# A change to a kernel

A Trainium2 kernel in raw Bass. Each change is traced through the code before it is run; then its result is given, and at the end why.

## The inputs

From the reference program:

~~~python
kernel_name = 'mk_adj_preln_d4_adj_r2_5a9217'
~~~

The reference program's inputs, by name, type and shape:

~~~text
x: float32 [2048, 128]
adj: float32 [2048, 2048]
L0_gnn_weight: float32 [128, 128]
L0_gnn_att_weight: float32 [4, 64]
L2_gnn_W: float32 [3, 128, 128]
L3_gnn_W: float32 [128, 128]
L3_gnn_a: float32 [1, 256]
~~~

## The kernel

This version passes the check below. Parts that the changes do not touch are left out, as marked.

~~~python
import math
import concourse.bass as bass
from concourse import mybir
from contextlib import ExitStack
F32 = mybir.dt.float32
F32R = mybir.dt.float32r
I32 = mybir.dt.int32
BF16 = mybir.dt.bfloat16
U32 = mybir.dt.uint32
ALU = mybir.AluOpType
ACT = mybir.ActivationFunctionType
AX_X = mybir.AxisListType.X
P = 128
N = 2048
T = N // P
D = 128
H = 4
F = D // H
F1 = F + 1
HALF = N // 2
HT = T // 2
GT = 4
NG = T // GT
# ... lines 24 to 26 left out
WC = H * F1 + H
WP = D + 2 * H
PG = -(-T // 3)
CHUNKS = ((0, 6), (6, 13), (13, 16))
HP = P // 2
JW = CHUNKS[2][0]
NC = len(CHUNKS)
# ... lines 34 to 60 left out
def gnn_stack(nc, x, adj, w0, att0, w2, w3, a3, out):
    ctx = ExitStack()
    with ctx:
        def at(name, kb, shape, dt=F32):
            return nc.alloc_sbuf_tensor_at(name, shape, dt, offset=int((kb + LOW) * KB))
        def sem(name):
            return ctx.enter_context(nc.semaphore(name))
        A = at("A", 0, [P, T, N], BF16)
# ... lines 69 to 72 left out
        WH = WX[:, :, 0:H * F1].rearrange("p t (h f) -> p t h f", f=F1)
        B = 144.5
# ... lines 75 to 85 left out
        whc = [at(f"whc_{e}", B + 2.25 * e, [P, T, F1]) for e in range(2)]
        oT = [at(f"oT_{e}", B + 5 + 4 * e, [F1, HALF]) for e in range(2)]
# ... lines 88 to 93 left out
        O = at("O", B + 57, [P, T, H, F1])
        pmcol, p2col, c2col = (at(name, B + 65.5 + 0.25 * k, [P, H, T]) for k, name in enumerate(("pmcol", "p2col", "c2col")))
        Oc = at("Oc", 136, [P, T, H, F1])
        slots = at("slots", B + 48, [P, T, T])
        G = [at(f"G_{b}", B + 4 * b, [P, T, P], BF16) for b in range(2)]
        zc = [at(f"zc_{b}", B + 8 + 6 * b, [P, NC, H, P]) for b in range(4)]
        wc = [at(f"wc_{b}", B + 32 + 1.75 * b, [P, NC, WC]) for b in range(4)]
        ATc = [at(f"ATc_{b}", B + 39 + 1.5 * b, [P, NC, P]) for b in range(2)]
        rows = [at(f"rows_{b}", B + 44 + 2 * b, [P, H * P]) for b in range(2)]
# ... lines 103 to 224 left out
        var = const("var", [P, T])
        power = const("power", [P, T])
        rstd = const("rstd", [P, T])
# ... lines 228 to 238 left out
        wsum = const("wsum", [P, H, F1])
# ... lines 240 to 258 left out
        var_ready = sem("var_ready")
        rstd_ready = sem("rstd_ready")
# ... lines 261 to 279 left out
        some_ready = sem("some_ready")
# ... lines 281 to 286 left out
        gathered = sem("gathered")
        w_copied = sem("w_copied")
        e_copied = sem("e_copied")
# ... lines 290 to 293 left out
        rows_loaded = [sem(f"rows_loaded{b}") for b in range(2)]
        zc_zero = sem("zc_zero")
        keys_ready = sem("keys_ready")
        near_ready = sem("near_ready")
        ind_ready = sem("ind_ready")
        tri_ready = sem("tri_ready")
        cn_copied = sem("cn_copied")
        prefix_bank = sem("prefix_bank")
        perm_ready = sem("perm_ready")
        perm_bank = sem("perm_bank")
        lh_ready = sem("lh_ready")
        idx_ready = sem("idx_ready")
        lo_bank = sem("lo_bank")
        lo_turned = sem("lo_turned")
        lo_stored = sem("lo_stored")
        oh_loaded = sem("oh_loaded")
        oh_ready = sem("oh_ready")
        at_stored = sem("at_stored")
        at_gathered = [sem(f"at_gathered{b}") for b in range(2)]
        r_bank = sem("r_bank")
        rs_ready = sem("rs_ready")
        es_ready = sem("es_ready")
        coef_ready = sem("coef_ready")
        line_ready = sem("line_ready")
        line_used = sem("line_used")
        f_ready = sem("f_ready")
        wl_ready = sem("wl_ready")
        side_ready = sem("side_ready")
        scaled_ready = sem("scaled_ready")
        clamped_ready = sem("clamped_ready")
        turn3 = sem("turn3")
        aT_ready = sem("aT_ready")
# ... lines 326 to 331 stand in the diff
        qt_ready = sem("qt_ready")
        w3_ready = sem("w3_ready")
        ln_ready = sem("ln_ready")
        ext_ready = sem("ext_ready")
        ext_bank = sem("ext_bank")
        guard_ready = sem("guard_ready")
        cur_ready = sem("cur_ready")
        uv_ready = sem("uv_ready")
        uv_free = sem("uv_free")
        p_ready = sem("p_ready")
        p_free = sem("p_free")
        oT_ready = sem("oT_ready")
        o_turned = sem("o_turned")
        o_kept = sem("o_kept")
        pieces_ready = sem("pieces_ready")
        ar_even = sem("ar_even")
        ar_odd = sem("ar_odd")
        mm_bank = sem("mm_bank")
        mm_copied = sem("mm_copied")
        shift_ready = sem("shift_ready")
        h1_ready = sem("h1_ready")
        acc_used = sem("acc_used")
        atr_ready = sem("atr_ready")
        xw_cur = sem("xw_cur")
        z_ready = sem("z_ready")
        den_ready = sem("den_ready")
        lo_ready = sem("lo_ready")
        num_bank = sem("num_bank")
        num_free = sem("num_free")
        dT_ready = sem("dT_ready")
        rec_ready = sem("rec_ready")
        att_ready = sem("att_ready")
        att_free = sem("att_free")
        u_bank = sem("u_bank")
        uT_ready = sem("uT_ready")
        u_turned = sem("u_turned")
        un_ready = sem("un_ready")
        pmax = sem("pmax")
        rec_seq = sem("rec_seq")
        act_seq = sem("act_seq")
        leaky_ready = sem("leaky_ready")
        dmax = sem("dmax")
        x_final = sem("x_final")
# ... lines 375 to 381 stand in the diff
            engine.sem_inc(passed, 1)
        def choose(engine, layer, by_slots, over_all):
            first = layer == 0
            engine.wait_ge(choice, 2 if first else 3)
            flag = engine.alloc_register(f"dense_{layer}_" + str(engine.engine).split(".")[-1])
            engine.reg_load(flag, (dense if first else dense3)[0:1, 0:1])
            with engine.If_ne(flag, 0):
                over_all()
            with engine.Else():
                by_slots()
        def sweep(engine, tile_step):
            for it in range(2):
                tile_step(it, it)
            with engine.Fori(1, HT - 1) as g:
                for b in range(2):
                    tile_step(2 * g + b, b)
            for it in range(T - 2, T):
                tile_step(it, it % 2)
        def within(it, ahead):
            return not isinstance(it, int) or 0 <= it + ahead < T
        def rounds(engine, lead, follow):
            lead(0, 0)
            for it in range(2):
                lead(it + 1, it + 1)
                follow(it, it)
            with engine.Fori(0, T // 4 - 1) as g:
                for k in range(2, 6):
                    lead(4 * g + k + 1, (k + 1) % 4)
                    follow(4 * g + k, k % 4)
            lead(T - 1, 3)
            follow(T - 2, 2)
            follow(T - 1, 3)
        def steps(engine, lead, follow, turn=None):
            lead(0, 0, 0)
            for half in range(2):
                s0 = T * half
                with engine.Fori(0, HT - 1) as g:
                    for b in range(2):
                        lead(s0 + 2 * g + b + 1, 2 * g + b + 1, (b + 1) % 2)
                        follow(s0 + 2 * g + b, 2 * g + b, b, half)
                lead(s0 + T - 1, T - 1, 1)
                follow(s0 + T - 2, T - 2, 0, half)
                if half == 0:
                    if turn is not None:
                        turn()
                    lead(T, 0, 0)
                follow(s0 + T - 1, T - 1, 1, half)
        block = ctx.enter_context(nc.Block())
        @block.sync
        def _(sp):
            sp.dma_start(X[:, :, :], x.rearrange("(t p) f -> p t f", p=P)).then_inc(x_loaded, 16)
            def load(it, b):
                sp.dma_start(a32[b][:, :], adj[bass.ds(it * P, P), :]).then_inc(a_loaded[b], 16)
            for b in range(4):
                load(b, b)
            with sp.Fori(1, NG) as g:
                for b in range(4):
                    sp.wait_ge(a_ready, 4 * g + b - 3)
                    load(4 * g + b, b)
            sp.wait_ge(tau_turned, 1)
            sp.dma_start(tau[:, :], tauT[:, :]).then_inc(tau_stored, 16)
            sp.wait_ge(tau_stored, 16)
            def store_rows(jt):
                sp.dma_start(at_rows[P * jt:P * jt + P, :], AT[:, jt, :]).then_inc(at_stored, 16)
            def by_slots():
# ... lines 447 to 452 stand in the diff
            def over_all():
                for jt in range(T):
                    store_rows(jt)
            for grp in range(2):
                sp.wait_ge(at_copied[grp], T + 2)
            choose(sp, 0, by_slots, over_all)
            sp.wait_ge(lo_turned, 1)
            sp.dma_start(lo_rows[:, :], loT[:, :]).then_inc(lo_stored, 16)
            sp.wait_ge(lo_stored, 16)
            sp.dma_start(OH[:, :, :].rearrange("p c q -> p (c q)"), lo_rows.rearrange("c q -> (c q)").partition_broadcast(P)
                         ).then_inc(oh_loaded, 16)
            outT = out.rearrange("(t p) f -> p t f", p=P)
            for q in range(NG):
                ts = slice(GT * q, GT * q + GT)
                sp.wait_ge(x_final, q + 1)
                sp.dma_start(outT[:, ts, :], X[:, ts, :]).then_inc(stored, 16)
            sp.wait_ge(stored, 16 * NG)
        @block.gpsimd
        def _(pool):
            for free, count in CREDIT.items():
                pool.sem_inc(free, count)
            nc.gpsimd.memset(ones[:, :], 1.0).then_inc(const_ready, 1)
            nc.gpsimd.memset(zeros[:, :], 0.0).then_inc(const_ready, 1)
            nc.gpsimd.memset(power[:, :], -0.5).then_inc(const_ready, 1)
            nc.gpsimd.memset(WH[:, :, :, F:F1], 1.0).then_inc(const_ready, 1)
            nc.gpsimd.memset(onesb[:, :], 1.0).then_inc(const_ready, 1)
            nc.gpsimd.memset(halfb[:, :], 0.5).then_inc(const_ready, 1)
            pool.wait_ge(const_ready, 6)
            nc.gpsimd.affine_select(out=ident[:, :], in_=ones[:, :], compare_op=ALU.is_equal, fill=0.0, base=0,
                                    pattern=[[-1, P]], channel_multiplier=1).then_inc(const_ready, 1)
            pool.wait_ge(const_ready, 7)
            nc.gpsimd.tensor_copy(identb[:, :], ident[:, :]).then_inc(const_ready, 1)
            def rstd_of(layer):
                for q in range(NG):
                    ts = slice(GT * q, GT * q + GT)
                    pool.wait_ge(var_ready, NG * layer + q + 1)
                    nc.gpsimd.tensor_tensor(rstd[:, ts], var[:, ts], power[:, ts], ALU.pow).then_inc(rstd_ready, 1)
            def diagonal(dst, col, n):
# ... lines 491 to 494 left out
                nc.gpsimd.tensor_tensor(dst[:, :].rearrange("p (t q) -> p t q", q=P),
                                        ident[:, :].unsqueeze(1).to_broadcast([P, 4, P]),
                                        col.unsqueeze(2).to_broadcast([P, 4, P]), ALU.mult).then_inc(diag_ready, 1)
            nc.gpsimd.iota(thr[:, :], [[P, T]], base=1, channel_multiplier=0, allow_small_or_imprecise_dtypes=True).then_inc(keys_ready, 1)
            nc.gpsimd.iota(trow[:, :], [[1, T]], base=0, channel_multiplier=0, allow_small_or_imprecise_dtypes=True).then_inc(keys_ready, 1)
            nc.gpsimd.iota(hrow[:, :], [[1, T]], base=1, channel_multiplier=0, allow_small_or_imprecise_dtypes=True).then_inc(keys_ready, 1)
            nc.gpsimd.iota(pidx[:, :], [[0, 1]], base=0, channel_multiplier=1, allow_small_or_imprecise_dtypes=True).then_inc(keys_ready, 1)
            nc.gpsimd.iota(krow[:, :], [[1, KM]], base=0, channel_multiplier=0, allow_small_or_imprecise_dtypes=True).then_inc(keys_ready, 1)
            for k in range(KM):
                nc.gpsimd.memset(lim[:, k:k + 1], float(P * sum(c > k for c in KCAP))).then_inc(keys_ready, 1)
            nc.gpsimd.affine_select(out=tri2[:, :], in_=onesb[:, :], compare_op=ALU.is_ge, fill=0.0, base=0,
                                    pattern=[[1, P]], channel_multiplier=-1).then_inc(tri_ready, 1)
            rstd_of(0)
            pool.wait_ge(logits_ready, 1)
            pool.wait_ge(exp0_ready, 3)
            nc.gpsimd.affine_select(out=tri[:, :], in_=onesb[:, :], compare_op=ALU.is_ge, fill=0.0, base=0,
                                    pattern=[[1, P]], channel_multiplier=-1).then_inc(pieces0_ready, 1)
            count = 1
            for q in range(4):
                ts = slice(4 * q, 4 * q + 4)
                nc.gpsimd.tensor_tensor(rest0[:, :, 0:H * F1].rearrange("p t (h f) -> p t h f", f=F1), WH[:, ts, :, :],
                                        vcol[:, ts, :].unsqueeze(3).to_broadcast([P, 4, H, F1]),
                                        ALU.mult).then_inc(pieces0_ready, 1)
                nc.gpsimd.tensor_copy(rest0[:, :, H * F1:WC], WX[:, ts, H * F1:WC]).then_inc(pieces0_ready, 1)
                count += 2
                pool.wait_ge(pieces0_ready, count)
                for k, (dst, x0, x1) in enumerate((
                        (whp[:, ts, 0, :], rest0[:, :, :], None),
                        (rest0[:, :, :], rest0[:, :, :], whp[:, ts, 0, :]),
                        (whp[:, ts, 1, :], rest0[:, :, :], None),
                        (whp[:, ts, 2, :], rest0[:, :, :], whp[:, ts, 1, :]))):
                    if x1 is None:
                        step = nc.gpsimd.tensor_copy(dst, x0)
                    else:
                        step = nc.gpsimd.tensor_tensor(dst, x0, x1, ALU.subtract)
# ... lines 530 to 535 stand in the diff
                pool.wait_ge(guard_ready, 5)
                pool.wait_ge(bc_copied, 16)
                with pool.Fori(0, 2) as g:
                    for e in range(2):
                        h = 2 * g + e
                        pool.wait_ge(oT_ready, 4 * g + 2 * e + 2)
                        nc.gpsimd.tensor_copy(whc[e][:, :, :], WH[:, :, bass.ds(h, 1), :].rearrange("p t o f -> p t (o f)")).then_inc(cur_ready, 1)
                        nc.gpsimd.tensor_copy(cc[e][:, :], c1col[:, bass.ds(h, 1), :].rearrange("p o t -> p (o t)")).then_inc(cur_ready, 1)
                        nc.gpsimd.tensor_copy(cc2[e][:, :], c2col[:, bass.ds(h, 1), :].rearrange("p o t -> p (o t)")).then_inc(cur_ready, 1)
                        for half in range(2):
                            for k in range(4):
                                col = (pmcol, p2col)[k // 2]
                                t0 = HT * half + 4 * (k % 2)
# ... lines 549 to 568 stand in the diff
            for t in (0, 2):
                even_tile(t, T)
            rstd_group(2, NG - 1)
            pool.wait_ge(h_ready, 3 * NG)
            even_tile(4, T + 1)
            for t in range(6, T, 2):
                even_tile(t, T + t - 3)
            for t in range(0, T, 2):
                even_tile(t, 2 * T + t - 3)
                if t in (2 * GT, 3 * GT):
                    rstd_group(3, t // GT - 2)
                    pool.wait_ge(h_ready, 3 * NG + t // GT - 1)
            rstd_group(3, NG - 2)
            rstd_group(3, NG - 1)
            def over_all3():
                n0 = 48
                pool.wait_ge(logits_ready, 2)
                pool.wait_ge(rs_ready, 1)
                pool.wait_ge(qt_ready, NG)
                pool.wait_ge(bc_bank, n0)
                pool.wait_ge(bc_copied, n0)
                for k in range(8):
                    diagonal(diag3[k % 2], (c3, r3)[k // 4][:, 4 * (k % 4):4 * (k % 4) + 4], n0 + k)
                pool.wait_ge(bc_bank, n0 + 8)
                pool.wait_ge(bc_copied, n0 + 8)
                def z_step(jt, s=None):
                    for q in range(2):
                        if s is not None:
                            pool.wait_ge(lo_ready, 2 * s + q + 1)
                            if not isinstance(s, int):
                                apart(pool)
                        nc.gpsimd.tensor_tensor(zb[q][:, :, :],
                                                cB3[:, bass.ds(jt * P, P)].unsqueeze(1).to_broadcast([P, HT, P]),
                                                r3[:, HT * q:HT * q + HT].unsqueeze(2).to_broadcast([P, HT, P]),
                                                ALU.add).then_inc(z_ready, 1)
                def lo_step(s, jt, b):
                    for q in range(2):
                        pool.wait_ge(den_ready, 2 * s + q + 1)
                        qs = slice(HT * q, HT * q + HT)
# ... lines 608 to 640 left out
        def _(act):
# ... lines 642 to 668 left out
            for it in range(4, T):
                second_half(it - 3)
                convert(it)
                if it == 9:
                    act.wait_ge(guard_ready, 1)
                    nc.scalar.activation(qcol[:, :, :], qcol[:, :, :], ACT.Exp, scale=-0.8).then_inc(exp0_ready, 1)
                    nc.scalar.activation(vcol[:, :, :], WX[:, :, H * F1:WC], ACT.Exp, scale=0.2).then_inc(exp0_ready, 1)
                    act.wait_ge(exp0_ready, 2)
                    nc.scalar.activation(WX[:, :, H * F1:WC], WX[:, :, H * F1:WC], ACT.Exp, scale=0.8).then_inc(exp0_ready, 1)
            for it in range(T - 3, T):
                second_half(it)
            def over_all():
# ... lines 681 to 683 left out
                    nc.scalar.copy(cB[n // 4][:, (n % 4) * BANK:(n % 4 + 1) * BANK], bank[4 + n % 2][:, :]).then_inc(bc_copied, 1)
                with act.Fori(0, 2) as g:
                    for e in range(2):
                        for half in range(2):
                            u = 4 * g + 2 * e + half
                            for k in range(4):
                                n = 16 + 4 * u + k
                                lo = HALF * half + BANK * (k % 2)
                                act.wait_ge(bc_bank, n + 1)
                                nc.scalar.copy((pmB, p2B)[k // 2][:, lo:lo + BANK], bank[4 + k % 2][:, :]).then_inc(bc_copied, 1)
                            act.wait_ge(bc_copied, 16 + 4 * u + 4)
                            act.wait_ge(cur_ready, 6 * g + 3 * e + 3)
                            hs = slice(HALF * half, HALF * half + HALF)
                            for jt in range(T):
                                act.wait_ge(uv_free, T * u + jt + 1)
                                nc.scalar.activation(ub[jt % 2][:, :], pmB[:, hs], ACT.Exp, bias=cc[e][:, jt:jt + 1]).then_inc(uv_ready, 1)
                                nc.scalar.activation(vb[jt % 2][:, :], p2B[:, hs], ACT.Exp, bias=cc2[e][:, jt:jt + 1]).then_inc(uv_ready, 1)
                            act.wait_ge(p_free, T * u + T + 2)
                            act.wait_ge(o_turned, u + 1)
                            nc.scalar.copy(oT[half][:, 0:BANK], bank[2 * half][0:F1, :])
                            nc.scalar.copy(oT[half][:, BANK:HALF], bank[2 * half + 1][0:F1, :]).then_inc(oT_ready, 1)
                for q in range(NG - 1):
                    relu(q)
            def relu(q):
                act.wait_ge(shift_ready, q + 1)
                for t in range(GT * q, GT * q + GT):
                    last = nc.scalar.activation(h1[:, t, :], X[:, t, :], ACT.Relu, scale=rstd[:, t:t + 1],
                                                bias=var[:, t:t + 1])
                last.then_inc(h1_ready, 1)
            def slot_copies(it, b):
                act.wait_ge(gathered, it + 3)
# ... lines 715 to 720 stand in the diff
                act.wait_ge(pc_used, it + 5)
                if not isinstance(it, int):
                    apart(act)
                nc.scalar.copy(Oc[:, bass.ds(it, 1), :, :].rearrange("p o h f -> p (o h f)"),
                               bank[7][:, 0:H * F1]).then_inc(oc_copied, 1)
            def previous_output(it, b):
                if isinstance(it, int) and it == T - 1:
                    for q in range(NG - 1):
                        relu(q)
                if not isinstance(it, int) or it > 0:
                    copy_output(it - 1)
            def by_slots():
                rounds(act, slot_copies, previous_output)
                copy_output(T - 1)
                act.sem_inc(bc_copied, 48)
            choose(act, 0, by_slots, over_all)
            def first_products(turned, projected):
                for t in range(T):
                    q = t // GT
                    if t % GT == 0:
                        act.wait_ge(acc_used, q + 1)
                    act.wait_ge(mm_bank, t + 1)
                    nc.scalar.copy(accs[q % 2][:, t % GT, 0:PC],
                                   bank[t if t < AHEAD else (t - AHEAD) % 2][:, 0:PC]).then_inc(mm_copied, 1)
                    if t == 2 * GT - 1:
                        turned(0)
                    if t == PREFIX:
                        act.wait_ge(prefix_bank, 1)
                        nc.scalar.copy(CN[:, :], bank[6][:, 0:T * KS + KS]).then_inc(cn_copied, 1)
                    if t == 3 * GT - 1:
                        turned(1)
# ... lines 752 to 792 left out
            def projected3(q):
# ... lines 794 to 797 left out
                js = slice(q * BANK, q * BANK + BANK)
# ... lines 799 to 915 left out
        def _(pe):
# ... lines 917 to 922 left out
            def turn_tile(it):
# ... lines 924 to 931 left out
                pe.wait_ge(some_ready, it + 1)
# ... lines 933 to 973 left out
            for t in range(T):
                last = nc.tensor.matmul(bank[4][:, 0:H * F1], ones[:, :], WH[:, t, :, :].rearrange("p h f -> p (h f)"),
# ... lines 976 to 992 left out
            pe.wait_ge(some_ready, T + 2)
# ... lines 994 to 996 left out
            for first, end in CHUNKS:
                for jt in range(first, end - 1):
                    nc.tensor.matmul(ranks[:, :, jt + 1:end], onesb[:, :],
                                     some[:, :, jt:jt + 1].to_broadcast([P, T, end - 1 - jt]), start=False, stop=False)
            nc.tensor.matmul(ranks[:, :, JW:T], onesb[:, :], halfb[:, :].unsqueeze(2).to_broadcast([P, T, T - JW]),
# ... lines 1002 to 1007 left out
            def over_all():
                for n in range(16):
                    broadcast(diag, n, n % 2)
                with pe.Fori(0, 2) as g:
                    for e in range(2):
                        for half in range(2):
                            u = 4 * g + 2 * e + half
                            for k in range(4):
                                broadcast(diag, 16 + 4 * u + k, k % 2)
                            pe.wait_ge(cur_ready, 6 * g + 3 * e + 3)
                            pe.wait_ge(oT_ready, u + 3)
                            for jt in range(T):
                                pe.wait_ge(p_ready, T * u + jt + 1)
                                for c in range(2):
                                    last = nc.tensor.matmul(bank[2 * half + c][0:F1, :], whc[e][:, jt, :],
                                                            pb[jt % 2][:, BANK * c:BANK * c + BANK],
                                                            start=jt == 0, stop=jt == T - 1)
                                last.then_inc(p_free, 1)
                            pe.wait_ge(oT_ready, u + 5)
                            pe.wait_ge(o_kept, u + 1)
                            for t in range(HT):
                                last = nc.tensor.matmul(bank[6 + half][:, F1 * t:F1 * t + F1], oT[half][:, P * t:P * t + P],
                                                        ident[0:F1, 0:F1], start=True, stop=True)
                            last.then_inc(o_turned, 1)
            def gather(it, b):
                pe.wait_ge(g_ready, 2 * it + 2)
                pe.wait_ge(w_copied, it + 1)
                pe.wait_ge(e_copied, it + 1)
                for c, (first, end) in enumerate(CHUNKS):
                    for jt in range(first, end):
                        for k in range(3):
                            nc.tensor.matmul(bank[b % 2][:, WC * c:WC * c + WC], G[b % 2][:, jt, :], whp[:, jt, k, :],
                                             start=jt == first and k == 0, stop=jt == end - 1 and k == 2)
                        last = nc.tensor.matmul(bank[2 + b % 2][:, P * c:P * c + P], G[b % 2][:, jt, :],
                                                AT[:, jt, bass.ds(it * P, P)], start=jt == first, stop=jt == end - 1)
                last.then_inc(gathered, 1)
            def prepare(it, b):
                if not isinstance(it, int) or it < T - 1:
# ... lines 1046 to 1051 stand in the diff
                for h in range(H):
                    for c in range(NC):
                        last = nc.tensor.matmul(bank[7][:, F1 * h:F1 * h + F1], zc[b][:, c, h, :],
                                                wc[b][:, c, F1 * h:F1 * h + F1], start=c == 0, stop=c == NC - 1)
                last.then_inc(pc_used, 1)
            def by_slots():
                pe.wait_ge(pieces0_ready, 25)
                pe.wait_ge(zc_zero, 4)
                gather(0, 0)
                rounds(pe, prepare, slot_output)
                pe.sem_inc(bc_bank, 48)
            choose(pe, 0, by_slots, over_all)
            def first_part(t, b, first, end):
                for kt in range(first, end):
                    last = nc.tensor.matmul(bank[b][:, 0:PC], A[:, kt, t * P:t * P + P], pcs[:, kt, 0:PC],
                                            start=kt == 0, stop=kt == T - 1)
                return last
            def prefix():
                pe.wait_ge(tri_ready, 1)
                pe.wait_ge(ind_ready, 1)
                flat = I9[:, :, :].rearrange("p i k -> p (i k)")
                ranks9 = bank[6][:, 0:T * KS].rearrange("p (i k) -> p i k", k=KS)
                nc.tensor.matmul(bank[6][:, 0:T * KS], tri2[:, :], flat, start=True, stop=False)
                for it in range(T - 1):
                    nc.tensor.matmul(ranks9[:, it + 1:T, :], onesb[:, :],
                                     I9[:, it:it + 1, :].to_broadcast([P, T - 1 - it, KS]), start=False, stop=False)
                nc.tensor.matmul(bank[6][:, 0:T * KS], zeros[:, :], flat, start=False, stop=True)
                for it in range(T):
                    last = nc.tensor.matmul(bank[6][:, T * KS:T * KS + KS], onesb[:, :], I9[:, it, :], start=it == 0, stop=it == T - 1)
                last.then_inc(prefix_bank, 1)
            def first_product(turn, project):
                pe.wait_ge(pieces_ready, NG - 1)
# ... lines 1084 to 1129 left out
            def turn_group(layer, use):
                def run(q):
                    pe.wait_ge(h_ready, NG * layer + q + 1)
# ... lines 1133 to 1205 left out
            def over_all3():
# ... lines 1207 to 1211 left out
                for c in range(4):
                    last = nc.tensor.matmul(bank[4 + c][:, :], zeros[:, :], zeros[:, 0:1].to_broadcast([P, BANK]),
# ... lines 1214 to 1235 left out
                for c in range(4):
                    nc.tensor.matmul(bank[4 + c][:, :], zeros[:, :], zeros[:, 0:1].to_broadcast([P, BANK]),
# ... lines 1238 to 1277 left out
        def _(dve):
# ... lines 1279 to 1297 left out
            def group(q):
                return slice(GT * q, GT * q + GT)
            def moments(q):
# ... lines 1301 to 1306 left out
                nc.vector.tensor_scalar(var[:, group(q)], mv[:, group(q), 1:2].rearrange("p t o -> p (t o)"), EPS, None,
                                        ALU.add).then_inc(var_ready, 1)
            def normal(layer, q, dst):
                dve.wait_ge(rstd_ready, NG * layer + q + 1)
                for t in range(GT * q, GT * q + GT):
                    last = nc.vector.tensor_scalar(dst[:, t, :], X[:, t, :], mv[:, t, 0:1], rstd[:, t:t + 1],
# ... lines 1313 to 1331 left out
            def normal_group(layer, use, q, ring):
                dve.wait_ge(rstd_ready, NG * layer + q + 1)
                dve.wait_ge(hT_banks, 4 * use + max(0, q - 1))
                h = ring[q % 2]
                for k in range(GT):
                    t = GT * q + k
                    last = nc.vector.tensor_scalar(h[:, k, :], X[:, t, :], mv[:, t, 0:1], rstd[:, t:t + 1],
# ... lines 1339 to 1351 left out
            def first_half(it):
# ... lines 1353 to 1357 left out
                nc.vector.tensor_scalar(some[:, it, :], bank[6 + it % 2][:, 0:T], 0.0, None,
                                        ALU.is_gt).then_inc(some_ready, 1)
            def projected0(g):
                dve.wait_ge(wh_bank, g + 1)
                n = min(3, T - 3 * g)
                ts = slice(3 * g, 3 * g + n)
                b = bank[4 + g % 2][:, 0:WP * n].rearrange("p (t c) -> p t c", c=WP)
                nc.vector.tensor_copy(WH[:, ts, :, 0:F], b[:, :, 0:D].rearrange("p t (h f) -> p t h f", h=H))
                nc.vector.tensor_copy(pcol[:, ts, :], b[:, :, D:D + H])
                nc.vector.tensor_copy(ccol[:, ts, :], b[:, :, D + H:WP]).then_inc(wh_ready, 1)
# ... lines 1368 to 1397 left out
            nc.vector.tensor_copy(wsum[:, :, :].rearrange("p h f -> p (h f)"), bank[4][:, 0:H * F1]).then_inc(wsum_ready, 1)
# ... lines 1399 to 1404 left out
            Cs = ctop[:, :].unsqueeze(1).to_broadcast([P, T, H])
            then(nc.vector.tensor_tensor(qcol[:, :, :], pcol[:, :, :], Cs, ALU.add))
            then(nc.vector.tensor_scalar(qcol[:, :, :], qcol[:, :, :], 0.0, None, ALU.max))
            then(nc.vector.tensor_tensor(WX[:, :, H * F1:WC], ccol[:, :, :], Cs, ALU.subtract))
# ... lines 1409 to 1438 left out
            def finish(o, q):
                gq = group(q)
                then(nc.vector.tensor_scalar(tcol[:, gq, :].unsqueeze(3), o[:, gq, :, F:F1], 0.0, None, ALU.is_equal))
# ... lines 1442 to 1446 left out
                then(nc.vector.reciprocal(tcol[:, gq, :].unsqueeze(3), o[:, gq, :, F:F1]))
                then(nc.vector.tensor_tensor(o[:, gq, :, 0:F], o[:, gq, :, 0:F],
                                             tcol[:, gq, :].unsqueeze(3).to_broadcast([P, GT, H, F]), ALU.mult))
# ... lines 1450 to 1453 left out
            def shift(q):
                dve.wait_ge(rstd_ready, NG + q + 1)
                nc.vector.scalar_tensor_tensor(var[:, group(q)].unsqueeze(2), mv[:, group(q), 0:1], -1.0,
                                               rstd[:, group(q)].unsqueeze(2), ALU.mult, ALU.mult).then_inc(shift_ready, 1)
# ... lines 1458 to 1463 left out
            def over_all():
# ... lines 1465 to 1474 left out
                then(nc.vector.tensor_tensor(cmax[:, :, :], cmax[:, :, :],
                                             cmin[:, :].unsqueeze(1).to_broadcast([P, T, H]), ALU.add))
# ... lines 1477 to 1489 left out
                with dve.Fori(0, 2) as g:
                    for e in range(2):
                        for half in range(2):
# ... lines 1493 to 1495 left out
                                b = jt % 2
                                dve.wait_ge(uv_ready, 2 * n + 2)
                                nc.vector.tensor_tensor(ub[b][:, :], ub[b][:, :], vb[b][:, :], ALU.max).then_inc(pmax, 1)
                                dve.wait_ge(pmax, n + 1)
                                dve.wait_ge(p_free, n + 1)
                                nc.vector.tensor_tensor(pb[b][:, :], ub[b][:, :], AT[:, jt, HALF * half:HALF * half + HALF],
                                                        ALU.min).then_inc(p_ready, 1)
                                dve.wait_ge(p_ready, n + 1)
                                dve.sem_inc(uv_free, 1)
                            dve.wait_ge(o_turned, u + 3)
                            nc.vector.tensor_copy(O[:, HT * half:HT * half + HT, bass.ds(2 * g + e, 1), :].rearrange("p t o f -> p t (o f)"),
                                                  bank[6 + half][:, 0:HT * F1].rearrange("p (t f) -> p t f", f=F1)
                                                  ).then_inc(o_kept, 1)
                dve.wait_ge(o_kept, 8 + 2)
                for q in range(NG):
                    finish(O, q)
                    added(O, q)
                for q in range(NG - 1):
                    shift(q)
                first_splits()
            def one_hot(it, b):
                dve.wait_ge(gathered, it + 1)
                nc.vector.tensor_tensor(G[b % 2][:, 0:JW, :], iota[:, :].unsqueeze(1).to_broadcast([P, JW, P]),
                                        slotb[:, it, 0:JW].unsqueeze(2).to_broadcast([P, JW, P]),
                                        ALU.is_equal).then_inc(g_ready, 1)
                nc.vector.tensor_tensor(G[b % 2][:, JW:T, :].rearrange("p j (h s) -> p j h s", h=2),
                                        iota[:, HP:P].unsqueeze(1).unsqueeze(1).to_broadcast([P, T - JW, 2, HP]),
                                        slotb[:, it, JW:T].unsqueeze(2).unsqueeze(3).to_broadcast([P, T - JW, 2, HP]),
                                        ALU.is_equal).then_inc(g_ready, 1)
            def slot_weights(it, b):
                dve.wait_ge(w_copied, it + 3)
# ... lines 1527 to 1538 stand in the diff
                    if 0 < it < T - 1:
                        one_hot(it + 1, (it + 1) % 4)
                    slot_weights(it, it % 4)
                    q = (it - 5) // GT
                    if it >= 5 and it % GT == 1:
                        dve.wait_ge(oc_copied, GT * q + GT)
                        finish(Oc, q)
                    if it >= 6 and it % GT == 2:
                        added(Oc, (it - 6) // GT)
# ... lines 1548 to 1553 stand in the diff
                added(Oc, NG - 1)
            dve.wait_ge(choice, 1)
            one_hot(0, 0)
            one_hot(1, 1)
            for it in range(FOUND_FIRST, FOUND_SECOND):
                neighbours(it)
            choose(dve, 0, *counted(by_slots, over_all))
            shift(NG - 1)
            dve.wait_ge(h1_ready, NG)
            split(h1[:, group(NG - 1), :], pcs, NG - 1, rest)
            for k in range(2):
                then(nc.vector.tensor_tensor(a3B[:, k, :], a3B[:, k, :], W3[:, 0:D], ALU.mult))
                then(nc.vector.tensor_reduce(W3[:, D + k:D + k + 1], a3B[:, k, :], AX_X, ALU.add))
            nc.vector.tensor_copy(a3B[:, :, :], W3[:, D:D + 2].unsqueeze(2).to_broadcast([P, 2, D])).then_inc(w3_ready, 1)
            for it in range(FOUND_SECOND, FOUND_THIRD):
                neighbours(it)
            def layer1(q):
                dve.wait_ge(mm_copied, GT * q + GT + 2)
                gq = group(q)
                dg = accs[q % 2][:, :, 3 * D:PC].rearrange("p t o -> p (t o)")
                then(nc.vector.tensor_scalar(inv[:, gq], dg, 0.0, None, ALU.is_equal))
                then(nc.vector.tensor_tensor(deg[:, gq], dg, inv[:, gq], ALU.add))
                then(nc.vector.reciprocal(deg[:, gq], deg[:, gq]))
                then(nc.vector.tensor_scalar(inv[:, gq], dg, 0.0, None, ALU.not_equal))
                then(nc.vector.tensor_tensor(inv[:, gq], inv[:, gq], deg[:, gq], ALU.mult))
                join(accs, 0, q, sg)
                then(nc.vector.tensor_tensor(sg[:, :, :], sg[:, :, :], inv[:, gq].unsqueeze(2).to_broadcast([P, GT, D]),
                                             ALU.mult))
                then(nc.vector.tensor_tensor(X[:, gq, :], X[:, gq, :], sg[:, :, :], ALU.add))
                moments(q)
                if q == NG - 1:
                    first_pieces(q - 2)
# ... lines 1586 to 1589 left out
            def lists():
# ... lines 1591 to 1593 left out
                then(nc.vector.tensor_tensor(I9[:, :, 1:KM + 1], krow[:, :].unsqueeze(1).to_broadcast([P, T, KM]),
                                             rdeg[:, :].unsqueeze(2).to_broadcast([P, T, KM]), ALU.is_lt))
# ... lines 1596 to 1601 left out
                then(nc.vector.tensor_copy(L9[:, :, 0, 0], pidx[:, :].to_broadcast([P, T])))
                then(nc.vector.tensor_scalar(L9[:, :, 0, 1], trow[:, :], 1.0, None, ALU.add))
            def positions():
                dve.wait_ge(cn_copied, 1)
                then(nc.vector.tensor_tensor(D9[:, :, :], C9[:, :, 0:KS - 1], C9[:, :, 1:KS], ALU.subtract))
                then(nc.vector.tensor_tensor(D9[:, :, :], D9[:, :, :], n9[:, 1:KS].unsqueeze(1).to_broadcast([P, T, KS - 1]),
# ... lines 1608 to 1611 left out
                then(nc.vector.tensor_tensor(mask[:, :, :], pos[:, :].unsqueeze(2).to_broadcast([P, T, ET]),
                                             thr[:, 1:T].unsqueeze(1).to_broadcast([P, T, ET]), ALU.is_ge))
                then(nc.vector.tensor_reduce(ph[:, :], mask[:, :, :], AX_X, ALU.add))
                then(nc.vector.scalar_tensor_tensor(pl[:, :], ph[:, :], -float(P), pos[:, :], ALU.mult, ALU.add))
            def permutation():
                then(nc.vector.tensor_tensor(Q[:, :, :], iota[:, :].unsqueeze(1).to_broadcast([P, T, P]),
                                             pl[:, :].unsqueeze(2).to_broadcast([P, T, P]), ALU.is_equal))
                then(nc.vector.tensor_tensor(mask[:, :, :], trow[:, 0:ET].unsqueeze(1).to_broadcast([P, T, ET]),
                                             ph[:, :].unsqueeze(2).to_broadcast([P, T, ET]), ALU.is_equal))
                then(nc.vector.tensor_tensor(W[:, :, 0:ET, :], mask[:, :, :].unsqueeze(3).to_broadcast([P, T, ET, 2]),
                                             L9[:, :, 0:1, :].to_broadcast([P, T, ET, 2]), ALU.mult))
            def placed():
                for t0, t1 in CLASSES:
                    K, nt = KCAP[t0], t1 - t0
                    then(nc.vector.tensor_tensor(
                        W[:, :, NOFF[t0]:NOFF[t0] + K * nt, :].rearrange("p i (t k) c -> p i t (k c)", k=K),
                        mask[:, :, t0:t1].unsqueeze(3).to_broadcast([P, T, nt, 2 * K]),
                        L9[:, :, 1:K + 1, :].rearrange("p i k c -> p i (k c)").unsqueeze(2).to_broadcast([P, T, nt, 2 * K]),
# ... lines 1630 to 1648 left out
            def high_rows():
                then(nc.vector.tensor_tensor(himask[:, :, :], LH[:, :, 1].unsqueeze(2).to_broadcast([P, PAIRS, T]),
                                             hrow[:, :].unsqueeze(1).to_broadcast([P, PAIRS, T]), ALU.is_equal))
# ... lines 1652 to 1694 left out
            for col, k in ((c3, 0), (r3, 1)):
                nc.vector.tensor_copy(col[:, :].unsqueeze(2), CR[:, :, k:k + 1])
            nc.vector.tensor_scalar(c3s[:, :].unsqueeze(2), CR[:, :, 0:1], 0.01, None, ALU.mult).then_inc(logits_ready, 1)
# ... lines 1698 to 1719 left out
            lo = slice(ALONE, ET)
# ... lines 1721 to 1737 left out
            then(nc.vector.tensor_copy(Ro[:, ALONE:ET, :], R[:, NOFF[ALONE]:PAIRS].unsqueeze(2).to_broadcast(
                [P, ET - ALONE, KM])))
            then(nc.vector.tensor_scalar(R1[:, :].unsqueeze(2), Ro[:, :, 0:1], -80.0, None, ALU.max))
# ... lines 1741 to 1774 left out
            def coefficients():
                dve.wait_ge(es_ready, 4)
                then(nc.vector.scalar_tensor_tensor(um[:, :].unsqueeze(2), Ro[:, :, 0:1], 0.5 * NONE, um[:, :].unsqueeze(2),
                                                    ALU.is_gt, ALU.mult))
                for es in (US, LS):
                    then(nc.vector.tensor_tensor(es[:, 0:ALONE, :], es[:, 0:ALONE, :],
                                                 inv1[:, 0:ALONE].unsqueeze(2).to_broadcast([P, ALONE, KM]), ALU.mult))
# ... lines 1782 to 1861 left out
~~~

## The check

Each version is built for the chip and then run in the instruction-level simulator with its race detector on. The run must end, and the outputs must be finite and agree with the reference within bounds. A version can fail by a data race, a semaphore race, a deadlock, NaN or inf, wrong values, a read of memory that it has not written, or a refusal by the build. The simulator fills memory that was never written with NaN and refuses most reads of bytes that still belong to an earlier tile. The race detector takes semaphore waits and drains, with what follows from them, as order. Queue order serves between TensorE's matmuls and transposes, except in the row-tile case below; on another engine it does not order a compute instruction's write after an earlier compute instruction's read, whatever the distance. It also counts as data races, when nothing orders them, two engines on one PSUM bank and 32-partition quadrant, reads included; two matmuls from different row tiles of one tiling mode into one bank and quadrant; and two Pool instructions in which different Q7 cores both read or both write the same 16 partitions, the cores being counted from each operand's start partition. A wait on an engine's compute instruction covers its earlier compute instructions. Most reads of SBUF or PSUM bytes last written under another tensor's name are refused, padding included.

## Change 1, to the kernel above

~~~diff
--- before.py
+++ after.py
@@ -326,6 +326,7 @@
         u3_bank = sem("u3_bank")
         u3_split = sem("u3_split")
         pc_ready = sem("pc_ready")
+        third_ready = sem("third_ready")
         pc_used = sem("pc_used")
         oc_copied = sem("oc_copied")
         rp_ready = sem("rp_ready")
@@ -375,7 +376,7 @@
         passed = sem("passed")
         stored = sem("stored")
         CREDIT = {uv_free: 2, p_free: 2, oT_ready: 4, o_turned: 2, o_kept: 2, at_copied[0]: 2, at_copied[1]: 2, mm_copied: 2,
-                  some_ready: 2, gathered: 2, w_copied: 2, e_copied: 2, pc_ready: 4,
+                  some_ready: 2, gathered: 2, w_copied: 2, e_copied: 2, pc_ready: 4, third_ready: 4,
                   acc_used: 2,
                   pc_used: 4, num_bank: 4, num_free: 4, att_ready: 2, att_free: 2}
         def apart(engine):
@@ -447,6 +448,7 @@
                 for it in range(T):
                     if it >= 2:
                         sp.wait_ge(pc_ready, it + 3)
+                        sp.wait_ge(third_ready, it + 3)
                     sp.dma_start(rows[it % 2][:, :], tau[H * it:H * it + H, :].rearrange("h p -> (h p)").partition_broadcast(P)
                                  ).then_inc(rows_loaded[it % 2], 16)
                     store_rows(it)
@@ -530,6 +532,10 @@
                     step.then_inc(pieces0_ready, 1)
                     count += 1
                     pool.wait_ge(pieces0_ready, count)
+            def rstd_group(layer, q):
+                ts = slice(GT * q, GT * q + GT)
+                pool.wait_ge(var_ready, NG * layer + q + 1)
+                nc.gpsimd.tensor_tensor(rstd[:, ts], var[:, ts], power[:, ts], ALU.pow).then_inc(rstd_ready, 1)
             def over_all():
                 for n in range(16):
                     diagonal(diag[n % 2], c1col[:, n // 4, 4 * (n % 4):4 * (n % 4) + 4], n)
@@ -549,20 +555,31 @@
                                 diagonal(diag[k % 2], col[:, bass.ds(h, 1), t0:t0 + 4].rearrange("p o t -> p (o t)"),
                                          16 + 16 * g + 8 * e + 4 * half + k)
                 pool.wait_ge(bc_bank, 48)
+                for q in range(NG - 1):
+                    rstd_group(1, q)
             def by_slots():
                 for b in range(4):
                     nc.gpsimd.memset(zc[b][0:HP, NC - 1, :, :], 0.0).then_inc(zc_zero, 1)
                 pool.sem_inc(diag_ready, 48)
                 pool.wait_ge(zc_zero, 4)
+                for it in range(T):
+                    b, c = it % 4, NC - 1
+                    pool.wait_ge(w_copied, it + 3)
+                    pool.wait_ge(e_copied, it + 3)
+                    pool.wait_ge(rows_loaded[it % 2], 16 * (it // 2) + 16)
+                    pool.wait_ge(pc_used, it + 1)
+                    for h in range(H):
+                        last = nc.gpsimd.scalar_tensor_tensor(
+                            zc[b][HP:P, c, h, :], rows[b % 2][HP:P, P * h:P * h + P],
+                            wc[b][HP:P, c, H * F1 + h:H * F1 + h + 1], ATc[b % 2][HP:P, c, :], ALU.max, ALU.mult)
+                    last.then_inc(third_ready, 1)
+                    if it >= 7 and it % GT == 3:
+                        rstd_group(1, (it - 7) // GT)
             choose(pool, 0, by_slots, over_all)
-            def rstd_group(layer, q):
-                ts = slice(GT * q, GT * q + GT)
-                pool.wait_ge(var_ready, NG * layer + q + 1)
-                nc.gpsimd.tensor_tensor(rstd[:, ts], var[:, ts], power[:, ts], ALU.pow).then_inc(rstd_ready, 1)
             def even_tile(t, done):
                 pool.wait_ge(mm_bank, done)
                 nc.gpsimd.tensor_copy(Ar[t % 4][:, :, :], AT[:, :, t * P:t * P + P]).then_inc(ar_even, 1)
-            rstd_of(1)
+            rstd_group(1, NG - 1)
             pool.wait_ge(h_ready, 2 * NG)
             for q in range(NG - 1):
                 rstd_group(2, q)
@@ -715,6 +732,7 @@
                 act.wait_ge(pc_used, it + 1)
                 nc.scalar.copy(wc[b][:, :, :].rearrange("p c w -> p (c w)"), bank[b % 2][:, 0:NC * WC]).then_inc(w_copied, 1)
                 act.wait_ge(pc_ready, it + 3)
+                act.wait_ge(third_ready, it + 3)
                 nc.scalar.copy(ATc[b % 2][:, :, :].rearrange("p c i -> p (c i)"),
                                bank[2 + b % 2][:, 0:NC * P]).then_inc(e_copied, 1)
             def copy_output(it):
@@ -1046,6 +1064,7 @@
                     gather(it + 1, (b + 1) % 4)
             def slot_output(it, b):
                 pe.wait_ge(pc_ready, it + 5)
+                pe.wait_ge(third_ready, it + 5)
                 pe.wait_ge(w_copied, it + 3)
                 if not isinstance(it, int) or it > 0:
                     pe.wait_ge(oc_copied, it)
@@ -1527,12 +1546,11 @@
                 dve.wait_ge(e_copied, it + 3)
                 dve.wait_ge(rows_loaded[it % 2], 16 * (it // 2) + 16)
                 dve.wait_ge(pc_used, it + 1)
-                for c in range(NC):
-                    ps = slice(0 if c < NC - 1 else HP, P)
+                for c in range(NC - 1):
                     for h in range(H):
                         last = nc.vector.scalar_tensor_tensor(
-                            zc[b][ps, c, h, :], rows[b % 2][ps, P * h:P * h + P],
-                            wc[b][ps, c, H * F1 + h:H * F1 + h + 1], ATc[b % 2][ps, c, :], ALU.max, ALU.mult)
+                            zc[b][:, c, h, :], rows[b % 2][:, P * h:P * h + P],
+                            wc[b][:, c, H * F1 + h:H * F1 + h + 1], ATc[b % 2][:, c, :], ALU.max, ALU.mult)
                 last.then_inc(pc_ready, 1)
             def by_slots():
                 for it in range(T):
@@ -1548,6 +1566,7 @@
                     if it >= 7 and it % GT == 3:
                         shift((it - 7) // GT)
                 dve.wait_ge(pc_ready, T + 4)
+                dve.wait_ge(third_ready, T + 4)
                 first_splits()
                 dve.wait_ge(oc_copied, T)
                 finish(Oc, NG - 1)
~~~

### Trace

1. The diff, hunk by hunk.
   - A new semaphore `third_ready`.
   - `CREDIT` gives it 4, as `pc_ready` has.
   - SP: before `rows[it % 2]` is reloaded, an extra wait `third_ready >= it + 3`.
   - Pool: `rstd_group` is defined earlier. `over_all` gains three `rstd_group(1, q)`. `by_slots` gains a 16-trip loop with four `scalar_tensor_tensor` on partitions 64..127 per trip (chunk 2 of `zc[b]`), then `rstd_group(1, (it - 7) // GT)` at it = 7, 11, 15. `rstd_of(1)` becomes `rstd_group(1, NG - 1)`.
   - ACT: before `ATc[b % 2]` is overwritten, a wait `third_ready >= it + 3`.
   - PE: before `slot_output`, a wait `third_ready >= it + 5`.
   - DVE: chunk 2 leaves `slot_weights`, and a wait `third_ready >= T + 4` is added before `first_splits`.

2. Counts. `third_ready` starts at 4 by Pool's `pool.sem_inc(free, count)`, and trip `it` of the Pool loop raises it to it + 5. PE at it = 0 waits for 5, which is trip 0; at it = 7 for 12, trip 7; at it = 15 for 20, trip 15. DVE's last wait is T + 4 = 20, also trip 15. ACT at it waits for it + 3, which is trips 0..it-2, the last user of `ATc[b % 2]`. SP waits for the same trips, the last users of `rows[it % 2]`. Only Pool increments this semaphore and nothing clears it in the printed lines, so no semaphore race is seen. In the dense branch nobody waits on it.

3. Is `zc[b]` free when Pool writes it? `pool.wait_ge(pc_used, it + 1)` with credit 4 means outputs 0..it-4 are done. That covers the previous user of the same one of four buffers. `wc[b]`: ACT waits `pc_used >= it + 1` before overwriting it, and output it-4 waited on `third_ready` for trip it-4, so Pool's scalar read is covered. The inputs `wc`, `ATc` and `rows` are waited for by `w_copied` and `e_copied >= it + 3` (copies 0..it) and `rows_loaded >= 16 * (it // 2) + 16`. Closed.

4. Who writes partitions 0..63 of chunk 2? The `memset(zc[b][0:HP, NC - 1, :, :], 0.0)` does, and PE waits `zc_zero >= 4`. DVE writes chunks 0 and 1 on all partitions, Pool writes 64..127 of chunk 2. There is no gap and no overlap.

5. Can the ring lock? Take trip 0. ACT `slot_copies(0)` waits `gathered >= 3` (gather 0), `pc_ready >= 3` and `third_ready >= 3`, both met by credits. DVE and Pool then run trip 0 separately. PE issues gathers 1 and 2 before output 0. Gather 2 needs `one_hot(2)`, issued at DVE trip 1 before `slot_weights(1)`, and copy 0. Both are available.
   Middle trip 7: DVE's `shift(0)` waits `rstd_ready >= 5`, so Pool must finish trip 7 and have `var_ready >= 5`. The latter comes from `added(Oc, 0)` at DVE trip 6, earlier on DVE's own queue. Pool trip 7 needs copy 7, and ACT for it needs gather 7 (`one_hot(7)` at DVE trip 6), `pc_ready >= 10` (slots 0..5) and `third_ready >= 10` (trips 0..5). All precede.
   Last trip: ACT's `previous_output(15)` runs `relu(0..2)`, waiting for `shift_ready >= 3`. That needs Pool trip 15 and `var_ready >= 7` from DVE trip 14. The latter needs `finish(Oc, 2)` at trip 13 with `oc_copied >= 12`, whose last copy is issued in ACT's follow of 12, before the relus. Copy 15 is ACT's lead before the relus. No cycle appears.

6. Values of the moved `rstd`. Layer 1 groups 0, 1, 2 are issued in the branch and group 3 after it, so `rstd_ready` still reaches 8 in order. `shift` overwrites `var` only after waiting `rstd_ready >= NG + q + 1`. In `over_all` the three groups follow `bc_bank >= 48`, and DVE's shifts there come after all `added`. The writer of `var` is covered by `var_ready`. Closed.

7. Operands of the new instruction: all are SBUF tensors, none PSUM, so the ban on Pool in PSUM is not touched. All inputs and the output start at partition 64, and the `[64, 1]` scalar too. Whether the builder takes `scalar_tensor_tensor` on Pool: the Trainium skill does not say, and no printed line uses it there. The arithmetic is the same max and mult as on DVE.

8. The partition range on Pool. The check counts cores from each operand's start partition, and it counts two Pool instructions as racing when different cores both read or both write the same 16 partitions with no order between them. For `rows[b % 2][HP:P, ...]`, start 64, core 0 has partitions 64..79 and core 3 has 112..127. For `var[:, ts]`, `power[:, ts]` and `rstd[:, ts]`, start 0, core 4 has 64..79 and core 7 has 112..127. So the new instructions and `rstd_group` use different cores on partitions 64..127, for reads and for writes. Is anything between them a wait on completion?

9. Trip 0 first. The earlier full-width work is followed by `pool.wait_ge(zc_zero, 4)`, on Pool's last memset, and a wait on an instruction covers the earlier ones. Trip 0 is clean. Trips 1 to 6 have only start-64 instructions, same core on the same partitions.

10. Trip 7. After `last.then_inc(third_ready, 1)` comes `rstd_group(1, 0)`, whose only wait is `pool.wait_ge(var_ready, NG * layer + q + 1)`, value 5. That increment comes from DVE's `moments` in `added(Oc, 0)` at trip 6. Its chain goes back through `finish(Oc, 0)`, `oc_copied >= 4`, outputs 0..3 and `third_ready` for trips 0..3, and through `slot_weights(6)`, whose waits reach back through ACT only to trip 4. Nothing in it waits for Pool's trip 7. So the four `scalar_tensor_tensor` of trip 7 (values 12 of `third_ready`) are unordered with the `pow`. The Trainium skill's GPSIMD page says consecutive Pool instructions are no barrier between Q7 cores, so queue order does not help.

11. The other side: is the `pow` of trip 7 ordered before the instructions of trip 8? Trip 8 waits for copies 0..8, `rows_loaded` and `pc_used >= 9`. Copy 8 needs gather 8 from `one_hot(8)`, issued at DVE trip 7 before `shift(0)`, so none follows `rstd_ready` 5. It is also open. The same pairing recurs at 11 and 15, and trip 15 also meets `rstd_group(1, 3)`.

12. Weighing. Buffers, counts and the ring close. The missing order between start-64 and start-0 Pool instructions is present whenever the slot branch runs; it does not depend on timing, since no wait connects them. The branch is chosen by data, and the lines setting `dense` are left out; a run on the dense branch would miss it. A build refusal of the Pool instruction is a smaller risk. The forecast is a data race at trip 7 of Pool's slot loop.

Verdict before the run: it fails with a data race (chance of passing: 17 in 100).

### Result

The version was refused by the build.

~~~text
ValueError: I-768: Engine Pool is invalid for TensorScalarPtr instruction. Must be DVE. A scalar_tensor_tensor runs only on the Vector engine (DVE), and the compiler refuses the program. Use nc.vector.scalar_tensor_tensor
  line 472, in gnn_stack: @block.gpsimd
  line 578, in _: choose(pool, 0, by_slots, over_all)
  line 392, in choose: by_slots()
  line 572, in by_slots: last = nc.gpsimd.scalar_tensor_tensor(
~~~

## Trying a fix

The build stops at line 572, inside Pool's `by_slots`, called through `choose` at 392 and 578. Change 1 moved chunk 2 to `nc.gpsimd.scalar_tensor_tensor`, which the builder makes a TensorScalarPtr instruction and accepts only on DVE. Step 7 left that acceptance open. A repair must keep the third on Pool with an instruction Pool has: two `tensor_tensor` calls over all heads, first max with the broadcast `wc` column, then mult with `ATc`. The second reads the first's output, so it needs a wait; `zc_zero`, at 4 before the loop, can count it as it + 5. The refusal also hides the open order of steps 8 to 11: start-64 and start-0 operands put different cores on partitions 64..127. The `pow` therefore needs a wait on `third_ready` before it and on `rstd_ready` after it.

~~~diff
--- before.py
+++ after.py
@@ -569,11 +569,17 @@
                     pool.wait_ge(rows_loaded[it % 2], 16 * (it // 2) + 16)
                     pool.wait_ge(pc_used, it + 1)
-                    for h in range(H):
-                        last = nc.gpsimd.scalar_tensor_tensor(
-                            zc[b][HP:P, c, h, :], rows[b % 2][HP:P, P * h:P * h + P],
-                            wc[b][HP:P, c, H * F1 + h:H * F1 + h + 1], ATc[b % 2][HP:P, c, :], ALU.max, ALU.mult)
-                    last.then_inc(third_ready, 1)
+                    nc.gpsimd.tensor_tensor(zc[b][HP:P, c, :, :],
+                                            rows[b % 2][HP:P, :].rearrange("p (h q) -> p h q", q=P),
+                                            wc[b][HP:P, c, H * F1:WC].unsqueeze(2).to_broadcast([HP, H, P]),
+                                            ALU.max).then_inc(zc_zero, 1)
+                    pool.wait_ge(zc_zero, it + 5)
+                    nc.gpsimd.tensor_tensor(zc[b][HP:P, c, :, :], zc[b][HP:P, c, :, :],
+                                            ATc[b % 2][HP:P, c, :].unsqueeze(1).to_broadcast([HP, H, P]),
+                                            ALU.mult).then_inc(third_ready, 1)
                     if it >= 7 and it % GT == 3:
-                        rstd_group(1, (it - 7) // GT)
+                        q = (it - 7) // GT
+                        pool.wait_ge(third_ready, it + 5)
+                        rstd_group(1, q)
+                        pool.wait_ge(rstd_ready, NG + q + 1)
             choose(pool, 0, by_slots, over_all)
             def even_tile(t, done):
~~~

Pool already runs `tensor_tensor` with broadcast inputs, so the refusal should go. PE's wait for `zc_zero` 4 stays safe, because Pool adds to it only after its own wait for 4. Pool waits for its own work around each `pow`, which closes the core hazard without a cycle. The remaining risks are `ALU.max` on Pool, which no printed line shows, the sliced patterns starting at partition 64, and a conflict in a left-out line. They are moderate. Chance of passing: 83 in 100.

The patched version was refused by the build.

~~~text
AssertionError: tensor_tensor on nc.gpsimd: max with in0 dt.float32, in1 dt.float32 and out dt.float32 has no Pool-engine datapath: with a floating-point out the Pool engine runs only pow, or add, subtract and mult on floating-point inputs (neuron-cc: NCC_IBIR766 "the Pool engine only supports pow/add/subtract/mult for float TensorTensor", or NCC_IXCG966 / NCC_IXCG083 when in0 is a 32- or 64-bit integer); use nc.vector.tensor_tensor
  line 472, in gnn_stack: @block.gpsimd
  line 584, in _: choose(pool, 0, by_slots, over_all)
  line 392, in choose: by_slots()
  line 571, in by_slots: nc.gpsimd.tensor_tensor(zc[b][HP:P, c, :, :],
~~~

### A second try, on top of the first

The run shows that the first refusal is gone, but the patch fell short: its choice of `tensor_tensor` with `ALU.max` is refused at line 571. The message says that with a floating-point output Pool runs only pow, add, subtract and mult, and here both inputs and the output are float32. The trip needs a max with the `wc` column and then a mult by `ATc`; Pool can do only the second. The repair gives the max of chunk 2 to DVE, ahead of its chunk 0 and 1 instructions, so that `pc_ready` at it + 5 covers it. Pool waits for that count and keeps the mult. `zc_zero` returns to four increments. Pool waits on its own `third_ready` at it + 5 each trip, which also keeps the `pow` apart from both neighbouring trips together with the `rstd_ready` wait.

~~~diff
--- before.py
+++ after.py
@@ -569,15 +569,11 @@
                     pool.wait_ge(rows_loaded[it % 2], 16 * (it // 2) + 16)
                     pool.wait_ge(pc_used, it + 1)
-                    nc.gpsimd.tensor_tensor(zc[b][HP:P, c, :, :],
-                                            rows[b % 2][HP:P, :].rearrange("p (h q) -> p h q", q=P),
-                                            wc[b][HP:P, c, H * F1:WC].unsqueeze(2).to_broadcast([HP, H, P]),
-                                            ALU.max).then_inc(zc_zero, 1)
-                    pool.wait_ge(zc_zero, it + 5)
+                    pool.wait_ge(pc_ready, it + 5)
                     nc.gpsimd.tensor_tensor(zc[b][HP:P, c, :, :], zc[b][HP:P, c, :, :],
                                             ATc[b % 2][HP:P, c, :].unsqueeze(1).to_broadcast([HP, H, P]),
                                             ALU.mult).then_inc(third_ready, 1)
+                    pool.wait_ge(third_ready, it + 5)
                     if it >= 7 and it % GT == 3:
                         q = (it - 7) // GT
-                        pool.wait_ge(third_ready, it + 5)
                         rstd_group(1, q)
                         pool.wait_ge(rstd_ready, NG + q + 1)
@@ -1553,4 +1549,8 @@
                 dve.wait_ge(rows_loaded[it % 2], 16 * (it // 2) + 16)
                 dve.wait_ge(pc_used, it + 1)
+                nc.vector.tensor_tensor(zc[b][HP:P, NC - 1, :, :],
+                                        rows[b % 2][HP:P, :].rearrange("p (h q) -> p h q", q=P),
+                                        wc[b][HP:P, NC - 1, H * F1:WC].unsqueeze(2).to_broadcast([HP, H, P]),
+                                        ALU.max)
                 for c in range(NC - 1):
                     for h in range(H):
~~~

Pool now runs only a float mult, which the message allows. DVE's max comes before the instruction that raises `pc_ready` to it + 5, and output it waits for both semaphores, so reuse of `zc`, `wc`, `rows` and `ATc` stays guarded. At trip 7 DVE signals before `shift(0)`, so Pool's new wait makes no cycle. What remains is a hidden race or a conflict with a left-out line, a smaller risk than the tested refusals. Chance of passing: 86 in 100.

The patched version passed the check.

The run confirms that the build takes a float mult on Pool behind DVE's max; the patched version was not run on a chip. The patch cures the refusal, but the max of chunk 2 leaves Pool, so half of the moved work is given up. "Pool can do only the second" is too broad: that message speaks of `tensor_tensor`. No run tested the waits around `rstd_group` alone. Pool's older input waits could likely now go.

## Why change 1 failed

The build decides by the pair of engine and instruction, while it traces Pool's block, so buffers, counts and data play no part. Both rules come from the messages: a `scalar_tensor_tensor` belongs to DVE, and a `tensor_tensor` max with a floating-point output has no Pool form, while mult on floating-point inputs has one. Before the change, DVE did the whole operation on all three chunks.

The patched version splits it between two engines. DVE's max stands ahead of the instruction that raises `pc_ready`, and Pool waits for that count before it multiplies by `ATc`, so the arithmetic is the same max followed by mult.

The order that steps 8 to 11 found missing was never reached by the first version. Its rule is that Pool instructions in which different Q7 cores both read or both write the same 16 partitions need a completion wait or an explicit drain between them. Before the change Pool had no start-64 operand in the printed lines. The patched version waits on `third_ready` before each `pow` of the loop and on `rstd_ready` after it.

On a chip. The build refuses this version, so no program exists and nothing reaches a chip.

The trace in hindsight. Step 7 met the deciding place and passed over it: "Whether the builder takes `scalar_tensor_tensor` on Pool" was left open, and step 12 called a refusal "a smaller risk" without support. The printed Pool code showed `tensor_tensor`, `tensor_copy`, `memset`, `iota` and `affine_select`, while every printed `scalar_tensor_tensor` of the kernel before the change stood under `nc.vector`. The printed `tensor_tensor` calls on Pool also used only add, subtract, mult and pow, never max. These are hints; the rules themselves come from the messages.

Steps 8 to 11 describe a second fault, which no run showed, since it can be met only once the program has been built. It ranks behind any refusal. The patched version keeps start-64 operands and adds the missing waits. The end of step 11 is false where it says that trip 15 also meets `rstd_group(1, 3)`: that call waits for `var_ready` 8, which DVE raises in `added(Oc, NG - 1)` only after its own `dve.wait_ge(third_ready, T + 4)`, so trip 15 is ordered before it.

To carry over. When a compute instruction moves to another engine, first settle whether that engine may issue that very instruction with that operation and dtype: `scalar_tensor_tensor` builds only on the Vector engine, a float `tensor_tensor` max does not build on Pool, and a pairing of engine, instruction and operation that is used nowhere else deserves more weight than a hazard met only at run time.
